# A change to a kernel

A Trainium2 kernel in raw Bass. Each change is traced through the code before it is run; then its result is given, and at the end why.

## The inputs

From the reference program:

~~~python
kernel_name = 'mk_adj_ffn_d2_adj_r2_3c74ca'
~~~

The reference program's inputs, by name, type and shape:

~~~text
x: float32 [128, 64, 128]
adj: int32 [128, 64, 64]
nodemask: float32 [128, 64]
L0_gnn_weight: float32 [3, 128, 128]
L0_gnn_w_ih: float32 [384, 128]
L0_gnn_w_hh: float32 [384, 128]
L0_gnn_b_ih: float32 [384]
L0_gnn_b_hh: float32 [384]
L0_ffn_Wg: float32 [8, 128]
L0_ffn_bg: float32 [8]
L0_ffn_W1: float32 [8, 512, 128]
L0_ffn_b1: float32 [8, 512]
L0_ffn_W2: float32 [8, 128, 512]
L0_ffn_b2: float32 [8, 128]
L1_gnn_W_fwd: float32 [128, 128]
L1_gnn_W_bwd: float32 [128, 128]
L1_gnn_W_loop: float32 [128, 128]
L1_gnn_Wg_fwd: float32 [128, 128]
L1_gnn_Wg_bwd: float32 [128, 128]
L1_gnn_Wg_loop: float32 [128, 128]
L1_gnn_b_fwd: float32 [39, 128]
L1_gnn_b_bwd: float32 [39, 128]
L1_gnn_b_loop: float32 [1, 128]
L1_gnn_bg_fwd: float32 [39, 128]
L1_gnn_bg_bwd: float32 [39, 128]
L1_gnn_bg_loop: float32 [1, 128]
L1_ffn_Wr: float32 [128, 8]
L1_ffn_br: float32 [8]
L1_ffn_ln_g: float32 [8, 128]
L1_ffn_ln_b: float32 [8, 128]
L1_ffn_W1: float32 [8, 128, 512]
L1_ffn_b1: float32 [8, 512]
L1_ffn_W2: float32 [8, 512, 128]
L1_ffn_b2: float32 [8, 128]
~~~

## The kernel

This version passes the check below. Parts that the changes do not touch are left out, as marked.

~~~python
from contextlib import ExitStack
import concourse.bass as bass
from concourse import mybir
F32 = mybir.dt.float32
F16 = mybir.dt.float16
I32 = mybir.dt.int32
ALU = mybir.AluOpType
ACT = mybir.ActivationFunctionType
AX_X = mybir.AxisListType.X
P = 128
NODES = 64
E = 8
HID = 512
CH = HID // P
LAYERS = 3
QUAD = 4
GT = 4
# ... lines 18 to 23 stand in the diff
PS = AS * WS
EPS = 1e-5
BIG = 3.0e38
def flat(ap):
    return ap.rearrange("p a b -> p (a b)")
def wait_from(eng, sem, value):
    if not isinstance(value, int) or value > 0:
        eng.wait_ge(sem, value)
def turns(eng, n, step):
    step(0)
    with eng.Fori(1, n) as i:
        step(i)
def program(nc, ins, out):
    TOK = ins["x"].shape[0] * NODES
    NT = TOK // P
# ... lines 39 to 60 stand in the diff
        ones = sb("ones", [P, P], F16)
        ones16 = sb("ones16", [1, P], F16)
        hold = sb("hold", [P, 1], F32)
        mhalf = sb("mhalf", [P, GT], F32)
# ... lines 65 to 70 stand in the diff
        gru_b = sb("gru_b", [P, 5], F32)
        b2rows = sb("b2rows", [1, 2, 2, E * P], F16)
        relbias = sb("relbias", [1, 2, 2 * P], F16)
        gate_b = sb("gate_b", [P, 2, E], F32)
        S = sb("S", [P, NT, E], F32)
        prob = sb("prob", [P, 2, NT], F32)
        pos = sb("pos", [P, 2, NT], I32)
# ... lines 78 to 81 left out
        banks = [ctx.enter_context(nc.psum_tensor(f"bank{i}", [P, 512], F32)) for i in range(8)]
        dma_sems = [ctx.enter_context(nc.semaphore(f"indexed{i}")) for i in range(8)]
        zeroed = ctx.enter_context(nc.semaphore("slots_zeroed"))
        phase(nc, setup, ins, locals())
        phase(nc, first_norm, locals())
# ... lines 87 to 97 stand in the diff
    had = list(nc.free_semaphores)
    run(nc, *args)
    used = sorted(had[:had.index(nc.free_semaphores[0])])
    if not used:
        return
    with nc.Block() as block:
        @block.gpsimd
        def _(pool):
            first = used[0]
            for a, b in zip(used, used[1:] + [None]):
                if b != a + 1:
                    pool.sem_clear(range(first, a + 1))
                    first = b
def setup(nc, ins, k):
    X, ADJ, MASK = k["X"], k["ADJ"], k["MASK"]
    banks, VT, NT, NBLK = k["banks"], k["VT"], k["NT"], k["NBLK"]
    ident, identf = k["ident"], k["identf"]
    with ExitStack() as ctx:
        def sb(name, shape, dt):
            return ctx.enter_context(nc.sbuf_tensor(name, shape, dt))
        def sem(name):
            return ctx.enter_context(nc.semaphore(name))
        V = sb("V", [P, P], F32)
        SM = sb("SM", [P, 15, P], F32)
        ST = sb("ST", [P, 12, P], F32)
        b2f = sb("b2f", [1, 2, E * P], F32)
# ... lines 124 to 142 stand in the diff
                sp.dma_start(dst, src).then_inc(loaded, 16)
                nsmall[0] += 16
            rows = lambda a: a.rearrange("e (c p) -> (e c) p", p=P)
            small(V[0:32, :], rows(ins["L0_ffn_b1"]))
# ... lines 147 to 163 left out
            small(gbf[:, 0, :], ins["L0_ffn_bg"].rearrange("(a e) -> a e", a=1).to_broadcast([P, E]))
            small(gbf[:, 1, :], ins["L1_ffn_br"].rearrange("(a e) -> a e", a=1).to_broadcast([P, E]))
            sp.dma_start(X[:, :, :], k["x_v"]).then_inc(x_loaded, 16)
            sp.wait_ge(x_loaded, 16)
# ... lines 168 to 174 stand in the diff
            pool.memset(k["ones"][:, :], 1.0)
# ... lines 176 to 181 stand in the diff
            pool.affine_select(out=k["before"][:, :], in_=k["before"][:, :], compare_op=ALU.is_ge, fill=1.0,
                               base=0, pattern=[[-1, P]], channel_multiplier=1).then_inc(consts, 1)
            for e in range(E):
                pool.memset(k["revidx"][:, e:e + 1], float(E - e)).then_inc(pchain, 1)
            pool.memset(MASK[:, :, :], 0.0).then_inc(mask_zero, 1)
# ... lines 187 to 196 stand in the diff
            pe.wait_ge(loaded, NSMALL)
            pe.wait_ge(vchain, 1)
            pe.transpose(banks[0][:, 0:k["NV"]], V[0:k["NV"], :], identf[0:k["NV"], 0:k["NV"]]).then_inc(small_ps, 1)
# ... lines 200 to 211 left out
        def _(dve):
            done = [0]
# ... lines 214 to 252 left out
            for h in range(2):
                part = slice(h * NODES, (h + 1) * NODES)
                dve.tensor_scalar(MASK[part, :, part], ADJ[part, :, :], 0, None, ALU.not_equal)
def tile_of(buf, t):
    return flat(buf[:, bass.ds(t, 1), :])
def tiles_of(buf, t, n):
    return buf[:, bass.ds(t, n), :]
def passes(pe, out, lhs, rhs, start, stop):
    pe.matmul(out, lhs(0), rhs(0), start=start, stop=False, skip_group_check=True)
    pe.matmul(out, lhs(0), rhs(1), start=False, stop=False, skip_group_check=True)
    return pe.matmul(out, lhs(1), rhs(0), start=False, stop=stop, skip_group_check=True)
# ... lines 264 to 289 left out
    def step(s, j):
        for d, do in stages:
            if not isinstance(s, int) or 0 <= s - d < n:
                do(s - d, (j - d) % ring)
# ... lines 294 to 301 left out
def first_norm(nc, k):
    X, ROWS, NG = k["X"], k["ROWS"], k["NG"]
    with ExitStack() as ctx:
        def sb(name, shape):
            return [ctx.enter_context(nc.sbuf_tensor(f"n_{name}{p}", shape, F32)) for p in range(2)]
        norm, st, mv, rstd = sb("norm", [P, GT, P]), sb("st", [P, GT, 6]), sb("mv", [P, GT, 2]), sb("rstd", [P, GT])
        lns = [ctx.enter_context(nc.semaphore("n_" + n)) for n in ("stats", "aggr", "var", "rstd", "norm")]
        hi, lo = (ctx.enter_context(nc.semaphore("n_" + n)) for n in ("hi", "lo"))
        block = ctx.enter_context(nc.Block())
        @block.vector
        def _(dve):
            def stats(g, p):
                part_norm(dve, k, lambda q: tile_of(X, GT * g + q), st[p], mv[p], lns, g + 1)
            def norms(g, p):
                wait_from(dve, hi, g - 1)
                finish_norm(dve, lambda q: tile_of(X, GT * g + q), lambda q: norm[p][:, q, :], mv[p], rstd[p], lns, g + 1)
            def los(g, p):
                dve.wait_ge(hi, g + 1)
                rows = tiles_of(ROWS, GT * g, GT)
                lo_part(dve, rows[:, :, P:2 * P], norm[p][:, :, :], rows[:, :, 0:P]).then_inc(lo, 1)
            staggered(dve, NG, 2, [(0, stats), (2, los), (1, norms)])
        @block.scalar
        def _(act):
            def his(g, p):
                act.wait_ge(lns[4], g + 1)
                act.activation(tiles_of(ROWS, GT * g, GT)[:, :, 0:P], norm[p][:, :, :], ACT.Copy, scale=AS).then_inc(hi, 1)
            staggered(act, NG, 2, [(0, his)])
        @block.gpsimd
        def _(pool):
            staggered(pool, NG, 2, [(0, lambda g, p: root(pool, k, mv[p], rstd[p], lns, g + 1))])
def gated_graph(nc, k):
    X, MASK, ROWS, WHH, WIH = k["X"], k["MASK"], k["ROWS"], k["WHH"], k["WIH"]
    ident, gru_b, banks = k["ident"], k["gru_b"], k["banks"]
    QUADS = k["NG"] // QUAD
    PER = LAYERS * QUAD
    with ExitStack() as ctx:
        def sb(name, shape, dt):
            return ctx.enter_context(nc.sbuf_tensor(name, shape, dt))
        def sem(name):
            return ctx.enter_context(nc.semaphore("a_" + name))
# ... lines 342 to 344 left out
        H = [sb(f"a_H{p}", [P, GW], F32) for p in four]
        two = range(2)
# ... lines 347 to 350 left out
        N = [sb(f"a_N{j}", [P, GW], F32) for j in two]
# ... lines 352 to 355 left out
        agg_ps, agg_hi, agg_lo, r_ps, z_ps, n_ps, r_sb, z_sb, y_sb = (
            sem(n) for n in ("agg_ps", "agg_hi", "agg_lo", "r_ps", "z_ps", "n_ps", "r_sb", "z_sb", "y_sb"))
        t1, t2, n_sb, u_sb, zh_sb, h_new, h_hi, h_lo = (
            sem(n) for n in ("t1", "t2", "n_sb", "u_sb", "zh_sb", "h_new", "h_hi", "h_lo"))
        tok_ps, tok_sb = sem("tok_ps"), sem("tok_sb")
# ... lines 361 to 364 left out
        def quads(eng, step):
            def quad(it):
                for s in range(PER):
                    step(PER * it + s, it, s // QUAD, s % QUAD)
            turns(eng, QUADS, quad)
        def has(m):
# ... lines 371 to 376 stand in the diff
                wait_from(pe, r_sb, n)
                passes(pe, BR[:, :], lambda s: WHH[:, s, 0:P], lambda s: hT[p][:, s, :], True, False)
                wait_from(pe, t1, n)
                passes(pe, BH[:, :], lambda s: WHH[:, s, 2 * P:], lambda s: hT[p][:, s, :], True, True)
                wait_from(pe, y_sb, n)
# ... lines 382 to 399 left out
            def turn_over(dst, p):
                for s in range(2):
                    for q in range(GT):
                        i = pe.transpose(dst[:, s, q * P:(q + 1) * P], hT[p][:, s, q * P:(q + 1) * P], ident[:, :])
                return i
# ... lines 405 to 468 left out
            def step(m, it, l, p):
                if l:
                    back(2 * QUAD * it + QUAD * (l - 1) + p + 1, p)
                else:
                    begin(QUAD * it + p, p)
                if has(m - 2):
                    new(m - 2, p % 2)
                act.wait_ge(agg_ps, m + 1)
                act.activation(agg[p % 2][:, 0, :], AG[p % 2][:, :], ACT.Copy).then_inc(agg_hi, 1)
                if has(m - 2):
                    hi(m - 2, (p - 2) % QUAD)
                if has(m - 1):
                    gates(m - 1, (p - 1) % 2)
# ... lines 482 to 515 left out
            def lo(n, p):
                dve.wait_ge(h_hi, n + 1)
                dve.tensor_tensor(hT[p][:, 1, :], H[p][:, :], hT[p][:, 0, :], ALU.subtract).then_inc(h_lo, 1)
            def step(m, it, l, p):
                if l == 0:
                    if has(m - PER):
                        end(QUAD * (it - 1) + p, p)
                    begin(QUAD * it + p, p)
                if has(m - 2):
                    state(m - 2, p % 2, (p - 2) % QUAD)
                dve.wait_ge(agg_hi, m + 1)
                dve.tensor_tensor(agg[p % 2][:, 1, :], AG[p % 2][:, :], agg[p % 2][:, 0, :], ALU.subtract)\
                    .then_inc(agg_lo, 1)
                if has(m - 2):
                    lo(m - 2, (p - 2) % QUAD)
                if has(m - 1):
                    inner(m - 1, (p - 1) % 2)
# ... lines 533 to 541 left out
        def _(pool):
            def step(m, it, l, p):
                if l == 0:
                    pool.wait_ge(start_H, QUAD * it + p + 1)
                pool.wait_ge(z_sb, m + 1)
                pool.tensor_tensor(Z[p % 2][:, :], Z[p % 2][:, :], H[p][:, :], ALU.mult).then_inc(zh_sb, 1)
            quads(pool, step)
def router(nc, k):
    X, ROWS, S, WGATE, NG, ident, banks = k["X"], k["ROWS"], k["S"], k["WGATE"], k["NG"], k["ident"], k["banks"]
    with ExitStack() as ctx:
        def sb(name, shape, dt=F32):
            return [ctx.enter_context(nc.sbuf_tensor(f"s_{name}{p}", shape, dt)) for p in range(2)]
        def sem(name):
            return ctx.enter_context(nc.semaphore("s_" + name))
        norm, st, mv, rstd = sb("norm", [P, GT, P]), sb("st", [P, GT, 6]), sb("mv", [P, GT, 2]), sb("rstd", [P, GT])
        xT = sb("xT", [P, 2, GW], F16)
        lns = [sem(n) for n in ("stats", "aggr", "var", "rstd", "norm")]
        hi, lo, t_ps, hi_T, lo_T, s_ps, score = (sem(n) for n in ("hi", "lo", "t_ps", "hi_T", "lo_T", "s_ps", "score"))
        TB, SC = banks[0:4], banks[4:6]
        block = ctx.enter_context(nc.Block())
        @block.vector
        def _(dve):
# ... lines 564 to 568 left out
            def los(g, p):
                dve.wait_ge(hi, g + 1)
                rows = tiles_of(ROWS, GT * g, GT)
# ... lines 572 to 578 left out
        def _(act):
            def his(g, p):
                act.wait_ge(lns[4], g + 1)
                act.activation(tiles_of(ROWS, GT * g, GT)[:, :, 0:P], norm[p][:, :, :], ACT.Copy, scale=AS).then_inc(hi, 1)
            def turned(g, p):
                act.wait_ge(t_ps, g + 1)
                wait_from(act, s_ps, g - 1)
                for s in range(2):
                    act.activation(xT[p][:, s, :], TB[2 * p + s][:, :], ACT.Copy).then_inc(hi_T, 1)
            staggered(act, NG, 2, [(2, turned), (0, his)])
# ... lines 589 to 608 left out
        def _(pool):
            staggered(pool, NG, 2, [(0, lambda g, p: root(pool, k, mv[p], rstd[p], lns, g + 1))])
def route(nc, k, tag):
    S, prob, pos, owner, revidx, banks = k["S"], k["prob"], k["pos"], k["owner"], k["revidx"], k["banks"]
    NT, NBLK = k["NT"], k["NBLK"]
    with ExitStack() as ctx:
        def sb(name, shape, dt):
            return ctx.enter_context(nc.sbuf_tensor("r" + tag + name, shape, dt))
        def sem(name):
            return ctx.enter_context(nc.semaphore("r" + tag + name))
        top = [sb(f"top{c}", [P, NT], F32) for c in range(2)]
        who = sb("who", [P, NT], F32)
# ... lines 621 to 627 left out
        full = sb("full", [P, E, 16 * 4], F32)
# ... lines 629 to 633 left out
        chain, picked, ranked, iota_done, weighed = (sem(n) for n in ("chain", "picked", "ranked", "iota", "weighed"))
        MAXB = NT * P // BLK
        block = ctx.enter_context(nc.Block())
        @block.gpsimd
# ... lines 638 to 643 stand in the diff
            def link(i):
                done[0] += 1
                i.then_inc(chain, 1)
                dve.wait_ge(chain, done[0])
# ... lines 648 to 700 left out
        def _(pe):
            pe.wait_ge(picked, 1)
            pe.matmul(banks[0][:, 0:NT * E], k["before"][:, :], flat(both[:, :, :]), start=True, stop=True)\
                .then_inc(ranked, 1)
            pe.matmul(banks[1][:, 0:NT * E], k["ones"][:, :], flat(both[:, :, :]), start=True, stop=True)\
                .then_inc(ranked, 1)
        @block.scalar
        def _(act):
# ... lines 709 to 728 stand in the diff
                sp.dma_start(w[:, :, :].rearrange("p s n -> p (s n)"), k["kept"][n]).then_inc(back, 16)
            sp.wait_ge(back, 32)
def scatter_weights(nc, ins, k, sent):
    W1, W2, VT, MASK, ADJ, banks, ident, NT = (k[n] for n in ("W1", "W2", "VT", "MASK", "ADJ", "banks", "ident", "NT"))
    with ExitStack() as ctx:
        def sb(name, shape, dt):
            return ctx.enter_context(nc.sbuf_tensor("w_" + name, shape, dt))
        def sem(name):
            return ctx.enter_context(nc.semaphore("w_" + name))
        N = E * HID
        stage = [sb(f"stage{m}", [P, N], F32) for m in range(2)]
        SPL = sb("SPL", [P, 2, N], F16)
        G = SPL[:, :, :].rearrange("p s n -> p (s n)").bitcast(F32)
        H = N // 2
        OUT = sb("OUT", [P, 2, H], F16)
        few = OUT[:, :, :].rearrange("p s n -> p (s n)")[:, 0:NT * NODES]
# ... lines 745 to 762 stand in the diff
                         ins["L0_ffn_W1"].rearrange("e (c p) d -> p (e c) d", p=P)).then_inc(loaded[0], 16)
            sp.dma_start(stage[1][:, :].rearrange("p (e h) -> p e h", e=E),
                         ins["L0_ffn_W2"].rearrange("e d h -> d e h")).then_inc(loaded[1], 16)
            sp.wait_ge(lo, 1)
            sp.dma_start(stage[0][:, :].rearrange("p (e h) -> p e h", e=E),
                         ins["L1_ffn_W1"].rearrange("e d h -> d e h")).then_inc(loaded[0], 16)
            sp.wait_ge(lo, 2)
            sp.dma_start(stage[1][:, :].rearrange("p (n d) -> p n d", d=P),
                         ins["L1_ffn_W2"].rearrange("e (c p) d -> p (e c) d", p=P)).then_inc(loaded[1], 16)
            for c in range(4):
                sp.wait_ge(lo2, c + 1)
                sp.dma_start(k["kept"][c // 2].rearrange("p (s n) -> p s n", s=2)[:, :, c % 2 * H:(c % 2 + 1) * H],
                             OUT[:, :, :]).then_inc(stored, 16)
# ... lines 776 to 782 stand in the diff
                    act.wait_ge(t_ps, 16)
                act.activation(SPL[:, 0, :], stage[m][:, :], ACT.Copy, scale=WS).then_inc(hi, 1)
                for b in range(16 * m, 16 * m + 16):
                    act.wait_ge(t_ps, b + 1)
                    act.activation(W[:, b // 8 % 2, (b % 8) * 512:(b % 8 + 1) * 512],
                                   banks[4 + b % 4][:, 0:256].bitcast(F16), ACT.Copy).then_inc(t_sb, 1)
# ... lines 789 to 797 left out
        def _(pe):
            for b in range(32):
                if b % 8 == 0:
                    pe.wait_ge(lo, 1 + b // 16)
# ... lines 802 to 809 left out
            for n in range(E * CH):
                i = pe.matmul(banks[0][:, n:n + 1], stage[0][:, n * P:(n + 1) * P],
                              VT[:, k["C_LNB"] + n // CH:k["C_LNB"] + n // CH + 1], start=True, stop=True)
# ... lines 813 to 823 stand in the diff
                    lambda: dve.tensor_tensor(few, few, few, ALU.mult),
                    lambda: dve.tensor_scalar(few, few, 400.0, None, ALU.is_lt))):
                step().then_inc(chain, 1)
                dve.wait_ge(chain, n + 1)
            dve.tensor_reduce(cnt[:, :], few, AX_X, ALU.add).then_inc(counted, 1)
            for m in range(2):
                dve.wait_ge(hi, m + 1)
                part(SPL[:, 1, :], stage[m][:, :], SPL[:, 0, :]).then_inc(lo, 1)
# ... lines 832 to 840 left out
            for c in range(4):
                dve.wait_ge(hi2, c + 1)
                part(OUT[:, 1, :], half_of(c), OUT[:, 0, :]).then_inc(lo2, 1)
            dve.wait_ge(b_ps, 1)
            dve.tensor_tensor(VT[:, k["C_B1B"]:k["C_B1B"] + E * CH], VT[:, k["C_B1B"]:k["C_B1B"] + E * CH],
# ... lines 846 to 899 stand in the diff
                pe.wait_ge(x_loaded[j], 16 * (i + 1))
# ... lines 901 to 926 stand in the diff
                return pe.value_load(owner[0:1, bass.ds(b, 1)], min_val=0, max_val=E - 1)
            turn_over(0, 0, 0)
            up(0, 0, who(0))
# ... lines 930 to 938 stand in the diff
        def _(act):
            def step(b, j, i):
                e = act.value_load(owner[0:1, bass.ds(b, 1)], min_val=0, max_val=E - 1)
                wait_from(act, y_ps, b - RING + 1)
                def hidden(c):
                    act.wait_ge(h_ps, 4 * b + c + 1)
                    wait_from(act, h_lo, 4 * b + c - 3)
                    act.activation(hf[c][:, :], HB[c][:, :], func, bias=VT[:, bass.ds(e * CH + b1_col + c, 1)],
# ... lines 947 to 953 stand in the diff
                    hi(c - 1)
                hi(CH - 1)
            rounds(act, step)
        @block.vector
        def _(dve):
# ... lines 959 to 968 stand in the diff
                if c == 2:
                    turned(1, 1)
                lo(0, 0, c)
# ... lines 972 to 995 stand in the diff
    with ExitStack() as ctx:
        def sb(name, shape, dt):
            return ctx.enter_context(nc.sbuf_tensor("c_" + name, shape, dt))
# ... lines 999 to 1005 stand in the diff
        sg = [sb(f"sg{p}", [P, GT, P], F32) for p in two]
        norm_c, rl = [sb("norm_c", [P, GT, P], F32)] * 2, [sb("rl", [P, GT, P], F32)] * 2
        tok_b, vs = [sb("tok_b", [P, 2, GT, P], F16)] * 2, [sb("vs", [P, 2, GT, P], F16)] * 2
# ... lines 1009 to 1018 left out
        VG = SIG
        VS = sb("VS", [P, 2, 2, P], F16)
# ... lines 1021 to 1027 stand in the diff
            sem(n) for n in ("hi_a", "lo_a", "a_ps", "a_sb", "v_ps", "sg_sb", "val_sb", "v_hi", "v_lo",
                             "rel_ps", "rel_sb", "x_rel"))
        hi_b, lo_b, b_ps, b_sb, score_ps, score, hi_c, lo_c = (
            sem(n) for n in ("hi_b", "lo_b", "b_ps", "b_sb", "score_ps", "score", "hi_c", "lo_c"))
        (rv_set, rows_packed, g_zero, g_clip, g_ps, g_at, g_hg_ps, g_hg, g_bias, g_sum, g_sig, g_val, g_hi, g_ops,
         g_used) = (sem("g_" + n) for n in ("rv", "packed", "zero", "clip", "ps", "at", "hgps", "hg", "bias", "sum",
# ... lines 1034 to 1036 left out
        TAh, TBh = halves(TA), halves(TBk)
# ... lines 1038 to 1040 left out
        def if_general(eng):
            n = eng.value_load(k["general"][0:1, 0:1], min_val=0, max_val=NT * P * NODES)
            return eng.If(n > 0)
        block = ctx.enter_context(nc.Block())
        @block.gpsimd
        def _(pool):
# ... lines 1047 to 1083 stand in the diff
                for s in range(2):
                    for q in range(GT):
                        i = pe.transpose(dst[:, s, q * P:(q + 1) * P], src[:, s, q, :], ident[:, :])
                return i
            def turn_a(g, p):
                pe.wait_ge(lo_a, g + 1)
                turn_over(TAh, tok_a[p]).then_inc(a_ps, 1)
# ... lines 1091 to 1148 left out
        def _(act):
# ... lines 1150 to 1181 left out
            def turned_b(g, p):
                act.wait_ge(b_ps, g + 1)
                wait_from(act, score_ps, g)
                act.activation(flat(xT_b[p][:, :, :]), flat(TBh), ACT.Copy).then_inc(b_sb, 1)
# ... lines 1186 to 1188 left out
                    .then_inc(hi_c, 1)
            staggered(act, NG, 2, [(2, relu), (1, sig), (0, his_a), (1, v_his), (0, turned_a), (1, general),
                                   (2, his_b), (2, turned_b), (2, his_c)])
# ... lines 1192 to 1198 stand in the diff
                for v in two:
                    dve.wait_ge(sg_sb, 2 * g + v + 1)
                    dve.scalar_tensor_tensor(out=val[p][:, 2 * v:2 * v + 2, :], in0=Vv[v][:, :, 0, :], scalar=1 / AS,
# ... lines 1202 to 1205 left out
            def sums(g, p):
                xg = flat(tiles_of(X, GT * g, GT))
                dve.wait_ge(rel_sb, g + 1)
                dve.tensor_tensor(xg, xg, flat(rl[p][:, :, :]), ALU.add).then_inc(x_rel, 1)
# ... lines 1210 to 1219 left out
            def general(g, p):
                with if_general(dve):
# ... lines 1222 to 1224 left out
                    for h in two:
                        part = slice(h * NODES, (h + 1) * NODES)
# ... lines 1227 to 1268 left out
            def los_c(g, p):
                dve.wait_ge(hi_c, g + 1)
                rows = tiles_of(ROWS, GT * g, GT)
                lo_part(dve, rows[:, :, P:2 * P], norm_c[p][:, :, :], rows[:, :, 0:P]).then_inc(lo_c, 1)
            def scores(g, p):
                dve.wait_ge(score_ps, g + 1)
                dve.tensor_tensor(tiles_of(S, GT * g, GT), SC[:, 0:GT * E].rearrange("p (q e) -> p q e", e=E),
                                  k["gate_b"][:, 1:2, :].to_broadcast([P, GT, E]), ALU.add).then_inc(score, 1)
            staggered(dve, NG, 2, [(0, mixture), (1, values), (0, norms_a), (2, sums), (0, los_a), (1, v_los),
                                   (1, general), (2, norms_b), (3, los_c), (2, los_b), (2, norms_c), (3, scores)])
def combine(nc, k):
    NG, X = k["NG"], k["X"]
    RG = 4
# ... lines 1282 to 1314 stand in the diff
    import concourse.bacc as _bacc
    from concourse import mybir as _mybir
# ... lines 1317 to 1325 left out
    shape = inputs["x"].shape
# ... lines 1327 to 1330 left out
~~~

## The check

Each version is built for the chip and then run in the instruction-level simulator with its race detector on. The run must end, and the outputs must be finite and agree with the reference within bounds. A version can fail by a data race, a semaphore race, a deadlock, NaN or inf, wrong values, a read of memory that it has not written, or a refusal by the build. The simulator fills memory that was never written with NaN and refuses most reads of bytes that still belong to an earlier tile.

## Change 1, to the kernel above

~~~diff
--- before.py
+++ after.py
@@ -18,6 +18,8 @@
 GW = GT * P
 BLK = 512
 RING = 3
+XRING = 6
+ROW = 2 * P + 4
 RELS = 39
 AS = 16.0
 WS = 64.0
@@ -39,22 +41,23 @@
     NG = NT // GT
     NBLK = 2 * TOK // BLK + E - 1
     NBLK += -NBLK % RING
-    NZERO = NBLK * BLK // (2 * P)
     x_v = ins["x"].rearrange("(t g) n d -> (g n) t d", g=2)
     out_v = out.rearrange("(t g) n d -> (g n) t d", g=2)
     adj_v = ins["adj"].rearrange("(t g) s n -> (g s) t n", g=2)
     with ExitStack() as ctx:
         def sb(name, shape, dt, c=ctx):
             return c.enter_context(nc.sbuf_tensor(name, shape, dt))
-        slots = nc.dram_tensor("slots", [NBLK * BLK, 2 * P], F16).ap()
+        slots = [nc.dram_tensor(f"slots{m}", [NBLK * BLK, ROW // 2], I32).ap() for m in range(2)]
         kept = [nc.dram_tensor(f"kept{m}", [P, 2 * E * HID], F16).ap() for m in range(2)]
-        results = nc.dram_tensor("results", [NBLK * BLK, P], F32).ap()
+        results = [nc.dram_tensor(f"results{m}", [2 * TOK, P], F32).ap() for m in range(2)]
         X = sb("X", [P, NT, P], F32)
         ADJ = sb("ADJ", [P, NT, NODES], I32)
         MASK = sb("MASK", [P, NT, P], F16)
         W1 = sb("W1", [P, 2, E * HID], F16)
         W2 = sb("W2", [P, 2, E * CH * P], F16)
-        ROWS = sb("ROWS", [P, NT, 2 * P], F16)
+        EMPTY = W1[:, 0, 0:GT * ROW].rearrange("p (r c) -> p r c", r=GT)
+        ROWS32 = sb("ROWS", [P, NT, ROW // 2], I32)
+        ROWS = ROWS32[:, :, :].bitcast(F16)
         ident = sb("ident", [P, P], F16)
         identf = sb("identf", [P, P], F32)
         before = sb("before", [P, P], F16)
@@ -65,6 +68,7 @@
         revidx = sb("revidx", [P, E], F32)
         WHH = sb("WHH", [P, 2, 3 * P], F16)
         WIH = sb("WIH", [P, LAYERS, 2, 3 * P], F16)
+        dest = WIH[:, 1, 0, 0:2 * NT].bitcast(I32)
         WREL = sb("WREL", [P, 3, 2, 2 * P], F16)
         WGATE = sb("WGATE", [P, 2, 2, E], F16)
         VT = sb("VT", [P, 96], F32)
@@ -87,11 +91,11 @@
         phase(nc, gated_graph, locals())
         phase(nc, router, locals())
         phase(nc, route, locals(), "1")
-        phase(nc, scatter_weights, ins, locals(), dma_sems[0])
+        phase(nc, scatter_weights, ins, locals(), dma_sems[0:2])
         phase(nc, experts, locals(), "1", ACT.Relu, C_B1A, 0)
         phase(nc, relational, ins, locals())
         phase(nc, route, locals(), "2")
-        phase(nc, scatter_reload, locals(), dma_sems[1])
+        phase(nc, scatter_reload, locals(), dma_sems[2:4])
         phase(nc, experts, locals(), "2", ACT.Gelu, C_B1B, 1)
         combine(nc, locals())
 def phase(nc, run, *args):
@@ -124,19 +128,17 @@
         rbf = sb("rbf", [1, 2 * P], F32)
         wr = sb("wr", [P, E], F32)
         gbf = sb("gbf", [P, 2, E], F32)
-        zero = k["W1"][:, 0, 0:4 * P]
         prod = sb("prod", [P, 6, 3 * P], F32)
         loaded = sem("small_loaded")
         x_loaded = sem("x_loaded")
         adj_loaded = sem("adj_loaded")
-        zeroed = k["zeroed"]
         consts = sem("consts")
         pchain, vchain = sem("pool_chain"), sem("dve_chain")
         small_ps, small_sb = sem("small_ps"), sem("small_sb")
         mask_zero = sem("mask_zero")
         nsmall = [0]
         block = ctx.enter_context(nc.Block())
-        slots = k["slots"]
+        EMPTY = k["EMPTY"]
         @block.sync
         def _(sp):
             def small(dst, src):
@@ -168,7 +170,7 @@
         NSMALL = nsmall[0]
         @block.gpsimd
         def _(pool):
-            pool.memset(zero, 0.0).then_inc(pchain, 1)
+            pool.memset(EMPTY[:, :, :], 0.0).then_inc(pchain, 1)
             pool.memset(ident[:, :], 0.0).then_inc(pchain, 1)
             pool.memset(identf[:, :], 0.0).then_inc(pchain, 1)
             pool.memset(k["before"][:, :], 0.0).then_inc(pchain, 1)
@@ -176,6 +178,8 @@
             pool.memset(k["mhalf"][:, :], -0.5)
             pool.memset(k["ones16"][:, :], AS).then_inc(consts, 1)
             pool.wait_ge(pchain, 4)
+            pool.iota(EMPTY[:, :, 2 * P:2 * P + 2].bitcast(I32), pattern=[[1, GT], [1, 1]], base=2 * NT * P,
+                      channel_multiplier=GT)
             for m in (ident, identf):
                 pool.affine_select(out=m[:, :], in_=m[:, :], compare_op=ALU.not_equal, fill=1.0, base=0,
                                    pattern=[[-1, P]], channel_multiplier=1).then_inc(consts, 1)
@@ -187,10 +191,6 @@
         @block.scalar
         def _(act):
             act.dma_start(ADJ[:, :, :], k["adj_v"]).then_inc(adj_loaded, 16)
-            act.wait_ge(pchain, 1)
-            zrows = slots.rearrange("(n p r) c -> n p (r c)", p=P, r=2)
-            for n in range(zrows.shape[0]):
-                act.dma_start(zrows[n], zero).then_inc(zeroed, 16)
         @block.tensor
         def _(pe):
             pe.wait_ge(consts, 4)
@@ -371,6 +371,12 @@
             return not isinstance(m, int) or m >= 0
         LAST = PER * QUADS
         block = ctx.enter_context(nc.Block())
+        @block.sync
+        def _(sp):
+            for slots in k["slots"]:
+                rows = slots.rearrange("(n p r) c -> n p (r c)", p=P, r=GT)
+                for n in range(k["NBLK"]):
+                    sp.dma_start(rows[n], flat(k["EMPTY"][:, :, :]).bitcast(I32)).then_inc(k["zeroed"], 16)
         @block.tensor
         def _(pe):
             def h_parts(n, p):
@@ -638,6 +644,7 @@
         def _(pool):
             pool.iota(steps[:, :], pattern=[[1, 2 * NBLK]], base=0, channel_multiplier=0,
                       allow_small_or_imprecise_dtypes=True).then_inc(iota_done, 1)
+            pool.iota(k["dest"], pattern=[[P, NT]], base=0, channel_multiplier=1)
         @block.vector
         def _(dve):
             done = [0]
@@ -709,20 +716,42 @@
             act.wait_ge(picked, 2)
             act.activation(prob[:, 0, :], gap[:, :], ACT.Sigmoid, scale=1 / PS)
             act.activation(prob[:, 1, :], gap[:, :], ACT.Sigmoid, scale=-1 / PS)
-def send_rows(pool, k, sent):
-    for t in range(k["NT"]):
-        for c in range(2):
-            pool.indirect_dma_start(
-                out=k["slots"], out_offset=bass.IndirectOffsetOnAxis(ap=k["pos"][:, c, t:t + 1], axis=0),
-                in_=k["ROWS"][:, t, :], in_offset=None).then_inc(sent, 16)
-    pool.wait_ge(sent, 32 * k["NT"])
+def label_rows(dve, k, c, h, labelled):
+    NT = k["NT"]
+    part = slice(h * NT // 2, (h + 1) * NT // 2)
+    ids = k["ROWS32"][:, part, P:P + 1]
+    shares = k["ROWS32"][:, part, P + 1:P + 2].bitcast(F32)
+    one = lambda a: a.rearrange("p (t o) -> p t o", o=1)
+    dve.tensor_scalar(ids, one(k["dest"][:, part]), c * NT * P, None, ALU.add)
+    dve.tensor_copy(shares, one(k["prob"][:, c, part])).then_inc(labelled, 1)
+def label_all(dve, k, labelled, sent):
+    for h in range(2):
+        label_rows(dve, k, 0, h, labelled)
+    for h in range(2):
+        dve.wait_ge(sent[h], 16 * (k["NT"] // 2))
+        label_rows(dve, k, 1, h, labelled)
+def send_rows(pool, k, slots, labelled, sent):
+    H = k["NT"] // 2
+    for c in range(2):
+        for h in range(2):
+            pool.wait_ge(labelled, 2 * c + h + 1)
+            for t in range(h * H, (h + 1) * H):
+                pool.indirect_dma_start(
+                    out=slots, out_offset=bass.IndirectOffsetOnAxis(ap=k["pos"][:, c, t:t + 1], axis=0),
+                    in_=k["ROWS32"][:, t, :], in_offset=None).then_inc(sent[h], 16)
+    for h in range(2):
+        pool.wait_ge(sent[h], 32 * H)
 def scatter_reload(nc, k, sent):
     with ExitStack() as ctx:
         back = ctx.enter_context(nc.semaphore("weights_back"))
+        labelled = ctx.enter_context(nc.semaphore("labelled2"))
         block = ctx.enter_context(nc.Block())
         @block.gpsimd
         def _(pool):
-            send_rows(pool, k, sent)
+            send_rows(pool, k, k["slots"][1], labelled, sent)
+        @block.vector
+        def _(dve):
+            label_all(dve, k, labelled, sent)
         @block.sync
         def _(sp):
             for n, w in enumerate((k["W1"], k["W2"])):
@@ -745,18 +774,18 @@
         def half_of(c):
             return (G, stage[1][:, :])[c // 2][:, c % 2 * H:(c % 2 + 1) * H]
         cnt = sb("cnt", [P, 1], F32)
-        onesf = sb("ones", [P, P], F32)
+        onesf = k["WIH"][:, 0, 0, 0:2 * P].bitcast(F32)
         loaded = [sem(f"loaded{m}") for m in range(2)]
-        stored = sem("stored")
+        stored, labelled = sem("stored"), sem("labelled")
         (hi, lo, t_ps, t_sb, gained, hi2, lo2, b_ps, b_new, chain, ones_set, counted, total) = (
             sem(n) for n in ("hi", "lo", "t_ps", "t_sb", "gained", "hi2", "lo2", "b_ps", "b_new", "chain",
                              "ones_set", "counted", "total"))
         block = ctx.enter_context(nc.Block())
         @block.gpsimd
         def _(pool):
-            pool.memset(onesf[:, :], 1.0).then_inc(ones_set, 1)
-            pool.wait_ge(k["zeroed"], k["NZERO"] * 16)
-            send_rows(pool, k, sent)
+            pool.memset(onesf, 1.0).then_inc(ones_set, 1)
+            pool.wait_ge(k["zeroed"], 2 * k["NBLK"] * 16)
+            send_rows(pool, k, k["slots"][0], labelled, sent)
         @block.sync
         def _(sp):
             sp.dma_start(stage[0][:, :].rearrange("p (n d) -> p n d", d=P),
@@ -776,7 +805,6 @@
             sp.wait_ge(stored, 64)
         @block.scalar
         def _(act):
-            act.wait_ge(k["zeroed"], k["NZERO"] * 16)
             for m, W in enumerate((W1, W2)):
                 act.wait_ge(loaded[m], 16)
                 if m:
@@ -813,11 +841,13 @@
             i.then_inc(b_ps, 1)
             pe.wait_ge(ones_set, 1)
             pe.wait_ge(counted, 1)
-            pe.matmul(banks[1][:, 0:1], onesf[:, :], cnt[:, :], start=True, stop=True).then_inc(total, 1)
+            pe.matmul(banks[1][:, 0:1], onesf, cnt[:, :], start=True, stop=True).then_inc(total, 1)
         @block.vector
         def _(dve):
             def part(out, src, first):
                 return dve.scalar_tensor_tensor(out=out, in0=src, scalar=WS, in1=first, op0=ALU.mult, op1=ALU.subtract)
+            for h in range(2):
+                label_rows(dve, k, 0, h, labelled)
             for n, step in enumerate((
                     lambda: dve.tensor_scalar(few, flat(ADJ[:, :, :]), 1, RELS + 2, ALU.max, ALU.min),
                     lambda: dve.tensor_scalar(few, few, 21.0, None, ALU.subtract),
@@ -846,54 +876,69 @@
                               banks[0][:, 0:E * CH], ALU.add).then_inc(b_new, 1)
             dve.wait_ge(total, 1)
             dve.tensor_copy(k["general"][:, :], banks[1][:, 0:1])
+            for h in range(2):
+                dve.wait_ge(sent[h], 16 * (NT // 2))
+                label_rows(dve, k, 1, h, labelled)
 def experts(nc, k, tag, func, b1_col, m):
     W1, W2, VT, b2rows, owner, banks, ident = (k[n] for n in ("W1", "W2", "VT", "b2rows", "owner", "banks", "ident"))
     NBLK = k["NBLK"]
-    x_rows = k["slots"].rearrange("(b p r) c -> p b (r c)", p=P, r=BLK // P)
-    y_rows = k["results"].rearrange("(b p r) c -> p b (r c)", p=P, r=BLK // P)
+    x_rows = k["slots"][m].rearrange("(b p r) c -> p b (r c)", p=P, r=BLK // P)
     with ExitStack() as ctx:
         def sb(name, shape, dt):
             return ctx.enter_context(nc.sbuf_tensor("e" + tag + name, shape, dt))
         def sem(name):
             return ctx.enter_context(nc.semaphore("e" + tag + name))
         ring = range(RING)
-        xs = [sb(f"xs{j}", [P, GT, 2, P], F16) for j in ring]
+        six = range(XRING)
+        xr = [k["ROWS32"][:, GT * j:GT * (j + 1), :] for j in six]
+        xs = [k["ROWS"][:, GT * j:GT * (j + 1), :] for j in six]
         xT = [sb(f"xT{j}", [P, 2, BLK], F16) for j in ring]
         hf = [sb(f"hf{c}", [P, BLK], F32) for c in range(CH)]
         hs = [sb(f"hs{j}", [P, 2, CH, BLK], F16) for j in ring]
         ys = [sb(f"ys{j}", [P, BLK], F32) for j in ring]
-        x_loaded = [sem(f"x_loaded{j}") for j in ring]
+        x_loaded = [sem(f"x_loaded{j}") for j in six]
         y_stored = [sem(f"y_stored{j}") for j in ring]
         xT_ps, xT_sb, h_ps, h_f32, h_hi, h_lo, y_ps, y_sb = (
             sem(n) for n in ("xT_ps", "xT_sb", "h_ps", "h_f32", "h_hi", "h_lo", "y_ps", "y_sb"))
         HB, TB, YB = banks[0:4], banks[4], banks[5:8]
         TBh = TB[:, :].bitcast(F16).rearrange("p (s n) -> p s n", s=2)
         def rounds(eng, step):
-            for j in ring:
+            whole = NBLK // XRING - 1
+            for j in six:
                 step(j, j, 0)
-            with eng.Fori(1, NBLK // RING - 1) as i:
-                for j in ring:
-                    step(RING * i + j, j, i)
-            for j in ring:
-                step(NBLK - RING + j, j, NBLK // RING - 1)
+            with eng.Fori(1, whole) as i:
+                for j in six:
+                    step(XRING * i + j, j, i)
+            for b in range(whole * XRING, NBLK):
+                step(b, b % XRING, b // XRING)
+        def uses(j, i):
+            return XRING // RING * i + j // RING
         last = lambda b: isinstance(b, int) and b == NBLK - 1
         block = ctx.enter_context(nc.Block())
         @block.sync
         def _(sp):
             def load(b, j):
-                sp.dma_start(xs[j][:, :, :, :].rearrange("p r s d -> p (r s d)"),
+                sp.dma_start(flat(xr[j]),
                              flat(x_rows[:, bass.ds(b, 1), :])).then_inc(x_loaded[j], 16)
-            for j in ring:
+            for j in six:
                 load(j, j)
             def step(b, j, i):
-                if not (isinstance(b, int) and b + RING >= NBLK):
-                    sp.wait_ge(xT_ps, b + 1)
-                    load(b + RING, j)
-                sp.wait_ge(y_sb, b + 1)
-                sp.dma_start(flat(y_rows[:, bass.ds(b, 1), :]), ys[j][:, :]).then_inc(y_stored[j], 16)
+                if not (isinstance(b, int) and b + XRING >= NBLK):
+                    sp.wait_ge(y_stored[j % RING], 16 * GT * (uses(j, i) + 1))
+                    load(b + XRING, j)
             rounds(sp, step)
+        @block.gpsimd
+        def _(pool):
+            for b in range(NBLK):
+                pool.wait_ge(y_sb, b + 1)
+                for q in range(GT):
+                    pool.indirect_dma_start(
+                        out=k["results"][m],
+                        out_offset=bass.IndirectOffsetOnAxis(ap=xr[b % XRING][:, q, P:P + 1], axis=0),
+                        in_=ys[b % RING][:, q * P:(q + 1) * P], in_offset=None, bounds_check=2 * k["NT"] * P - 1,
+                        oob_is_err=False).then_inc(y_stored[b % RING], 16)
             for j in ring:
-                sp.wait_ge(y_stored[j], 16 * (NBLK // RING))
+                pool.wait_ge(y_stored[j], 16 * GT * (NBLK // RING))
         @block.tensor
         def _(pe):
             def turn_over(b, j, i):
@@ -901,26 +946,26 @@
                 wait_from(pe, xT_sb, b)
                 for s in range(2):
                     for q in range(GT):
-                        t = pe.transpose(TBh[:, s, q * P:(q + 1) * P], xs[j][:, q, s, :], ident[:, :])
+                        t = pe.transpose(TBh[:, s, q * P:(q + 1) * P], xs[j][:, q, s * P:(s + 1) * P], ident[:, :])
                 t.then_inc(xT_ps, 1)
             def up(b, j, e):
                 pe.wait_ge(xT_sb, b + 1)
                 for c in range(CH):
                     wait_from(pe, h_f32, 4 * b + c - 3)
                     passes(pe, HB[c][:, :], lambda s: W1[:, s, bass.ds(e * HID + c * P, P)],
-                           lambda s: xT[j][:, s, :], True, True).then_inc(h_ps, 1)
+                           lambda s: xT[j % RING][:, s, :], True, True).then_inc(h_ps, 1)
             def down(b, j, e):
                 wait_from(pe, y_sb, b - RING + 1)
                 for q in range(GT):
-                    o = YB[j][:, q * P:(q + 1) * P]
+                    o = YB[j % RING][:, q * P:(q + 1) * P]
                     for s in range(2):
                         pe.matmul(o, k["ones16"][:, :], b2rows[:, m, s, bass.ds(e * P, P)],
                                   start=(q == 0 and s == 0), stop=False, skip_group_check=True)
                 pe.wait_ge(h_lo, 4 * b + 4)
                 for q in range(GT):
-                    o = YB[j][:, q * P:(q + 1) * P]
+                    o = YB[j % RING][:, q * P:(q + 1) * P]
                     for c in range(CH):
-                        t = passes(pe, o, lambda s: hs[j][:, s, c, q * P:(q + 1) * P],
+                        t = passes(pe, o, lambda s: hs[j % RING][:, s, c, q * P:(q + 1) * P],
                                    lambda s: W2[:, s, bass.ds(e * HID + c * P, P)], False, c == CH - 1)
                 t.then_inc(y_ps, 1)
             def who(b):
@@ -930,9 +975,9 @@
             turn_over(1, 1, 0)
             def step(b, j, i):
                 if not last(b):
-                    up(b + 1, (j + 1) % RING, who(b + 1))
+                    up(b + 1, (j + 1) % XRING, who(b + 1))
                 if not (isinstance(b, int) and b >= NBLK - 2):
-                    turn_over(b + 2, (j + 2) % RING, i + (j + 2) // RING)
+                    turn_over(b + 2, (j + 2) % XRING, i + (j + 2) // XRING)
                 down(b, j, who(b))
             rounds(pe, step)
         @block.scalar
@@ -947,7 +992,7 @@
                                    scale=1 / PS).then_inc(h_f32, 1)
                 def hi(c):
                     act.wait_ge(h_f32, 4 * b + c + 1)
-                    act.activation(hs[j][:, 0, c, :], hf[c][:, :], ACT.Copy, scale=AS).then_inc(h_hi, 1)
+                    act.activation(hs[j % RING][:, 0, c, :], hf[c][:, :], ACT.Copy, scale=AS).then_inc(h_hi, 1)
                 hidden(0)
                 for c in range(1, CH):
                     hidden(c)
@@ -959,10 +1004,10 @@
             def turned(b, j):
                 dve.wait_ge(xT_ps, b + 1)
                 wait_from(dve, h_ps, 4 * (b - RING + 1))
-                dve.tensor_copy(flat(xT[j][:, :, :]), flat(TBh)).then_inc(xT_sb, 1)
+                dve.tensor_copy(flat(xT[j % RING][:, :, :]), flat(TBh)).then_inc(xT_sb, 1)
             def lo(b, j, c):
                 dve.wait_ge(h_hi, 4 * b + c + 1)
-                dve.scalar_tensor_tensor(out=hs[j][:, 1, c, :], in0=hf[c][:, :], scalar=AS, in1=hs[j][:, 0, c, :],
+                dve.scalar_tensor_tensor(out=hs[j % RING][:, 1, c, :], in0=hf[c][:, :], scalar=AS, in1=hs[j % RING][:, 0, c, :],
                                          op0=ALU.mult, op1=ALU.subtract).then_inc(h_lo, 1)
             turned(0, 0)
             for c in range(CH):
@@ -972,24 +1017,25 @@
             def step(b, j, i):
                 for c in range(CH):
                     if c == 2 and not (isinstance(b, int) and b >= NBLK - 2):
-                        turned(b + 2, (j + 2) % RING)
+                        turned(b + 2, (j + 2) % XRING)
                     if not last(b):
-                        lo(b + 1, (j + 1) % RING, c)
+                        lo(b + 1, (j + 1) % XRING, c)
                 dve.wait_ge(y_ps, b + 1)
-                wait_from(dve, y_stored[j], i * 16)
-                dve.tensor_scalar(ys[j][:, :], YB[j][:, :], 1 / PS, None, ALU.mult).then_inc(y_sb, 1)
+                wait_from(dve, y_stored[j % RING], 16 * GT * uses(j, i))
+                for q in range(GT):
+                    t = dve.tensor_scalar(ys[j % RING][:, q * P:(q + 1) * P], YB[j % RING][:, q * P:(q + 1) * P],
+                                          xr[j][:, q, P + 1:P + 2].bitcast(F32), 1 / PS, ALU.mult, ALU.mult)
+                t.then_inc(y_sb, 1)
             rounds(dve, step)
 def mix(dve, k, G, t0, sem_half, sem_full, n):
+    xg = flat(tiles_of(k["X"], t0, GT))
     for c, done in ((0, sem_half), (1, sem_full)):
-        for q in range(GT):
-            x = tile_of(k["X"], t0 + q)
-            i = dve.scalar_tensor_tensor(out=x, in0=G[c][:, q, :], scalar=k["prob"][:, c, bass.ds(t0 + q, 1)], in1=x,
-                                         op0=ALU.mult, op1=ALU.add)
-        i.then_inc(done, 1)
+        dve.tensor_tensor(xg, xg, flat(G[:, c, :, :]), ALU.add).then_inc(done, 1)
         dve.wait_ge(done, n)
-def gather(pool, k, t, c, dst, sem):
-    pool.indirect_dma_start(out=dst, out_offset=None, in_=k["results"],
-                            in_offset=bass.IndirectOffsetOnAxis(ap=k["pos"][:, c, t:t + 1], axis=0)).then_inc(sem, 16)
+def fetch(sp, k, m, g, G, sem):
+    rows = k["results"][m].rearrange("(c t p) d -> p c t d", c=2, p=P)
+    for c in range(2):
+        sp.dma_start(G[:, c, :, :], rows[:, c, bass.ds(GT * g, GT), :]).then_inc(sem, 16)
 def relational(nc, ins, k):
     X, MASK, ADJ, ROWS, WREL, WGATE, S = (k[n] for n in ("X", "MASK", "ADJ", "ROWS", "WREL", "WGATE", "S"))
     ident, banks, NG, NT = k["ident"], k["banks"], k["NG"], k["NT"]
@@ -999,7 +1045,7 @@
         def sem(name):
             return ctx.enter_context(nc.semaphore("c_" + name))
         two = range(2)
-        G = [[sb(f"G{p}{c}", [P, GT, P], F32) for c in two] for p in two]
+        G = [sb(f"G{p}", [P, 2, GT, P], F32) for p in two]
         norm_a, norm_b = ([sb(f"norm_{n}{p}", [P, GT, P], F32) for p in two] for n in "ab")
         tok_a = [sb(f"tok_a{p}", [P, 2, GT, P], F16) for p in two]
         xT_a = [sb(f"xT_a{p}", [P, 2, GW], F16) for p in two]
@@ -1021,7 +1067,7 @@
         HOT = sb("HOT", [P, 2, P], F16)
         RV = sb("RV", [P, RELS], F32)
         relrows = nc.dram_tensor("relrows", [RELS, 4 * P], F32).ap()
-        gathered = k["dma_sems"][2:4]
+        gathered = [sem(f"fetched{p}") for p in two]
         half, full = sem("half"), sem("full")
         ln_a, ln_b, ln_c = ([sem(n + a) for n in ("stats", "aggr", "var", "rstd", "norm")] for a in "abc")
         hi_a, lo_a, a_ps, a_sb, v_ps, sg_sb, val_sb, v_hi, v_lo, rel_ps, rel_sb, x_rel = (
@@ -1047,37 +1093,29 @@
             for r in range(RELS):
                 i = pool.memset(RV[:, r:r + 1], float(r + 2))
             i.then_inc(rv_set, 1)
-            def fetch(g, tiles):
-                if g < NG:
-                    if g >= 2:
-                        pool.wait_ge(full, g - 1)
-                    for q in tiles:
-                        for c in two:
-                            gather(pool, k, GT * g + q, c, G[g % 2][c][:, q, :], gathered[g % 2])
-            fetch(0, range(GT))
-            fetch(1, range(GT))
             for s in range(NG + 2):
                 if s < NG:
                     root(pool, k, mv[0][s % 2], rstd[0][s % 2], ln_a, s + 1)
                 if s >= 2:
                     root(pool, k, mv[1][s % 2], rstd[1][s % 2], ln_b, s - 1)
-                fetch(s + 2, range(2))
-                if s >= 2:
                     root(pool, k, mv[2][s % 2], rstd[2][s % 2], ln_c, s - 1)
-                fetch(s + 2, range(2, GT))
         @block.sync
         def _(sp):
             for n, name in enumerate(("b_fwd", "bg_fwd", "b_bwd", "bg_bwd")):
                 sp.dma_start(relrows[:, n * P:(n + 1) * P], ins["L1_gnn_" + name]).then_inc(rows_packed, 16)
+            for g in two:
+                fetch(sp, k, 0, g, G[g], gathered[g])
             sp.wait_ge(rows_packed, 64)
-            with if_general(sp):
-                def group(g):
+            for g in range(NG):
+                with if_general(sp):
                     def rel(r):
                         wait_from(sp, g_used, (g * RELS + r) * GT)
                         sp.dma_start(BB[:, :, :, :].rearrange("p a b c -> p (a b c)"),
                                      relrows[bass.ds(r, 1), :].to_broadcast([P, 4 * P])).then_inc(g_bias, 16)
                     turns(sp, RELS, rel)
-                turns(sp, NG, group)
+                if g + 2 < NG:
+                    sp.wait_ge(full, g + 1)
+                    fetch(sp, k, 0, g + 2, G[g % 2], gathered[g % 2])
         @block.tensor
         def _(pe):
             def turn_over(dst, src):
@@ -1192,7 +1230,7 @@
         @block.vector
         def _(dve):
             def mixture(g, p):
-                dve.wait_ge(gathered[p], 64 * (g - p) + 128)
+                dve.wait_ge(gathered[p], 16 * (g - p) + 32)
                 mix(dve, k, G[p], GT * g, half, full, g + 1)
                 part_norm(dve, k, xs_of(g), st[0][p], mv[0][p], ln_a, g + 1)
             def values(g, p):
@@ -1282,33 +1320,31 @@
     with ExitStack() as ctx:
         def sem(name):
             return ctx.enter_context(nc.semaphore("d_" + name))
-        G = [[ctx.enter_context(nc.sbuf_tensor(f"d_G{p}{c}", [P, GT, P], F32)) for c in range(2)] for p in range(RG)]
-        gathered = k["dma_sems"][4:4 + RG]
+        G = [ctx.enter_context(nc.sbuf_tensor(f"d_G{p}", [P, 2, GT, P], F32)) for p in range(RG)]
+        fetched = [sem(f"fetched{p}") for p in range(RG)]
         half, full, stored = sem("half"), sem("full"), sem("stored")
         block = ctx.enter_context(nc.Block())
-        @block.gpsimd
-        def _(pool):
+        @block.sync
+        def _(sp):
             for g in range(NG):
                 if g >= RG:
-                    pool.wait_ge(full, g - RG + 1)
-                for q in range(GT):
-                    for c in range(2):
-                        gather(pool, k, GT * g + q, c, G[g % RG][c][:, q, :], gathered[g % RG])
+                    sp.wait_ge(full, g - RG + 1)
+                fetch(sp, k, 1, g, G[g % RG], fetched[g % RG])
         @block.vector
         def _(dve):
             def four(it):
                 for p in range(RG):
                     g = RG * it + p
-                    dve.wait_ge(gathered[p], 16 * 2 * GT * (it + 1))
+                    dve.wait_ge(fetched[p], 32 * (it + 1))
                     mix(dve, k, G[p], GT * g, half, full, g + 1)
             turns(dve, NG // RG, four)
-        @block.sync
-        def _(sp):
+        @block.scalar
+        def _(act):
             def group(g):
-                sp.wait_ge(full, g + 1)
-                sp.dma_start(k["out_v"][:, bass.ds(GT * g, GT), :], tiles_of(X, GT * g, GT)).then_inc(stored, 16)
-            turns(sp, NG, group)
-            sp.wait_ge(stored, 16 * NG)
+                act.wait_ge(full, g + 1)
+                act.dma_start(k["out_v"][:, bass.ds(GT * g, GT), :], tiles_of(X, GT * g, GT)).then_inc(stored, 16)
+            turns(act, NG, group)
+            act.wait_ge(stored, 16 * NG)
 _UNUSED = ("nodemask",)
 def kernel(**inputs):
     import numpy as _np
~~~

### Trace

1. Inventory of the diff, in order.
- Constants: XRING 6, ROW 260.
- `program`: NZERO goes. `slots` becomes two I32 DRAM tensors [NBLK*512, 130], and `results` two of [2*TOK, 128]. EMPTY views W1[:, 0, 0:1040], ROWS is an F16 view of ROWS32, and `dest` views WIH layer 1.
- Phases: `dma_sems[0:2]` and `[2:4]` replace single semaphores.
- `setup`: EMPTY is cleared and labelled by iota. The zero DMAs leave the Activation queue.
- `gated_graph`: SP issues 2*NBLK DMAs from EMPTY.
- `route`: iota of `dest`.
- `label_rows`, `label_all`, `send_rows`, `scatter_reload`: new id and share words, semaphores `labelled` and `sent[h]`.
- `scatter_weights`: `onesf` views WIH layer 0. Pool waits for zeroed, and act's zeroed wait is removed.
- `experts`: six input slots inside ROWS, results scattered by Pool.
- `mix`, `fetch`, `relational`, `combine`: plain loads on SP, stores on ACT.

2. Size and space. `few` holds NT*64 elements inside OUT's 4096, so NT is at most 64. At NT=64, TOK=8192 and NBLK=32+7=39, already a multiple of 3. ROWS grows by 8 bytes per tile, 512 in all. In `scatter_weights` the 512-byte `onesf` is dropped, so that phase grows by zero. `experts` loses three xs buffers of 2 KiB. The relational total cannot be formed from the printed lines; its growth is 512 bytes.

3. EMPTY. `pool.memset(EMPTY...)` is one of four pchain increments, and `pool.wait_ge(pchain, 4)` precedes the iota. Column 256:258 as I32 gives [P, 4, 1], matching pattern [[1,4],[1,1]]. The values are 2*NT*P + 4p + r, from 16384 up, while the later `bounds_check` is 16383. Padding rows are therefore skipped. Shapes: 1040 F16 are 520 I32, and one DRAM row group is 4*130=520. Each DMA covers 512 rows, so NBLK DMAs fill a slots tensor and 2*NBLK*16 is the exact total.

4. Who waits for those fills? They read W1 and write slots. Before the change, both Pool and act waited in `scatter_weights`. After it, Pool has `pool.wait_ge(k["zeroed"], 2 * k["NBLK"] * 16)` before `send_rows`, which closes the DRAM side for slots[0] and slots[1]. The SBUF side is different: act writes W1 for m=0, b=0 with `act.activation(W[:, b // 8 % 2, (b % 8) * 512:...]`. That is W1[:, 0, 0:512], inside EMPTY; b=1 and b=2 reach columns 512..1535, covering the rest.

5. Does anything else order that write after the fills' reads? Act waits `loaded[0]`, then `t_ps >= 1`. PE's t_ps follows `pe.wait_ge(lo, 1)`, DVE's lo follows `hi`, and act's hi follows loaded[0]. The DVE steps before lo are the labels of copy 0 and the count chain, neither waiting on `sent`. `ones_set` is incremented by Pool before its zeroed wait. No edge from zeroed reaches act. The Block ends between phases close instruction streams; the printed phases wait explicitly for their own DMAs (`sp.wait_ge(stored, 64)`, `sp.wait_ge(back, 32)`), and `gated_graph`'s SP block has no such wait.

6. One possible rescue: the fills and the stage[0] load are both issued by SP, and act waits for that load. The Trainium skill's DMA page says completion is not FIFO per issuing engine; its stronger statement is that a semaphore write follows earlier writes of the same SDMA engine. For a 128-partition load with k=16 that can cover the silicon. How the simulator's detector treats one queue is not shown. In terms of waits, the W1 reads and act's write are unordered. Some left-out lines of `scatter_weights` belong to act and PE, but no printed line supplies the edge.

7. Labels. DVE makes labelled 1, 2 for copy 0, and Pool sends 32 DMAs per half, so sent[0] reaches 512. DVE waits 16*(NT/2)=512, then rewrites the half and makes labelled 3. Pool's copy-1 DMAs of that half need labelled 3, so the sent counts cannot mix. The final wait of 32*H=1024 fits. `dest` lies in layer 1 of WIH and `onesf` in layer 0: disjoint, and `gated_graph` is finished with both. Ids reach 16383, exact in FP32.

8. Expert loop, NBLK=39: whole=5, prologue b=0..5, loop i=1..4 with b=6..29, tail 30..38 with j=b%6. uses(j,i)=2i+j//3 equals b//3. For b=0, SP waits y_stored[0] >= 64 before loading block 6 into slot 0; for b=9 (j=3, i=1), 64*4=256. DVE for b=3 waits 64 before rewriting ys[0], so block 3 cannot increment before block 0 is complete. Tail loads are 36, 37, 38 from b=30, 31, 32. The last Pool wait is 64*13=832, four DMAs for each of 13 blocks. PE needs block b+2 while loads stand up to six ahead, so no cycle forms.

9. Operands. DVE reads YB in PSUM with one SBUF pointer scalar and an immediate, writing SBUF FP32. The share word arrives with the row load that PE awaited, and xT_ps orders DVE behind it. Pool reads the id only after y_sb. SP overwrites the slot only after y_stored. ROWS is free by then, since `send_rows` waits for everything. The factor prob/PS once, then plain adds in `mix`, gives the same sum.

10. Fetch. Row c*NT*P + t*128 + p matches `dest` plus c*NT*P. `relational` waits 16*(g-p)+32: 32 for g=0, 64 for g=2. SP refetches G[g%2] after full >= g+1. The general branch for g needs mixture g+1, whose data was fetched at the end of iteration g-1 or initially, so it does not stall. `combine` waits 32*(it+1), two DMAs per trip, and refills after full; ACT stores end in a wait of 16*NG.

11. Weighing. Labels, ring counts, scatter targets and fetches hold. What remains is the removed act wait: 78 DMAs read W1 under `zeroed`, and act overwrites those columns with no wait leading back to that semaphore. The only doubt is whether shared SP issue counts as order. The forecast is a data race on W1 between the EMPTY fills and the first weight evacuation.

Verdict before the run: it fails with a data race (chance of passing: 42 in 100).

### Result

The version passed the check. It also gave the right result on a Trainium2 chip.

## Why change 1 passed

A near version produced NaN or inf:

~~~text
NonfiniteError: ROWS has 6 nan elements, 0.018028846153846156%
~~~

From that version to this one (the hunks that bear on the fault; 5 others are left out):

~~~diff
--- before.py
+++ after.py
@@ -48,7 +48,7 @@
         def sb(name, shape, dt, c=ctx):
             return c.enter_context(nc.sbuf_tensor(name, shape, dt))
-        slots = [nc.dram_tensor(f"slots{m}", [NBLK * BLK, ROW], F16).ap() for m in range(2)]
+        slots = [nc.dram_tensor(f"slots{m}", [NBLK * BLK, ROW // 2], I32).ap() for m in range(2)]
         kept = [nc.dram_tensor(f"kept{m}", [P, 2 * E * HID], F16).ap() for m in range(2)]
-        results = [nc.dram_tensor(f"results{m}", [2 * TOK + BLK, P], F32).ap() for m in range(2)]
+        results = [nc.dram_tensor(f"results{m}", [2 * TOK, P], F32).ap() for m in range(2)]
         X = sb("X", [P, NT, P], F32)
         ADJ = sb("ADJ", [P, NT, NODES], I32)
@@ -57,5 +57,6 @@
         W2 = sb("W2", [P, 2, E * CH * P], F16)
         EMPTY = W1[:, 0, 0:GT * ROW].rearrange("p (r c) -> p r c", r=GT)
-        ROWS = sb("ROWS", [P, NT, ROW], F16)
+        ROWS32 = sb("ROWS", [P, NT, ROW // 2], I32)
+        ROWS = ROWS32[:, :, :].bitcast(F16)
         ident = sb("ident", [P, P], F16)
         identf = sb("identf", [P, P], F32)
@@ -719,6 +720,6 @@
     NT = k["NT"]
     part = slice(h * NT // 2, (h + 1) * NT // 2)
-    ids = k["ROWS"][:, part, 2 * P:2 * P + 2].bitcast(I32)
-    shares = k["ROWS"][:, part, 2 * P + 2:2 * P + 4].bitcast(F32)
+    ids = k["ROWS32"][:, part, P:P + 1]
+    shares = k["ROWS32"][:, part, P + 1:P + 2].bitcast(F32)
     one = lambda a: a.rearrange("p (t o) -> p t o", o=1)
     dve.tensor_scalar(ids, one(k["dest"][:, part]), c * NT * P, None, ALU.add)
@@ -738,5 +739,5 @@
                 pool.indirect_dma_start(
                     out=slots, out_offset=bass.IndirectOffsetOnAxis(ap=k["pos"][:, c, t:t + 1], axis=0),
-                    in_=k["ROWS"][:, t, :], in_offset=None).then_inc(sent[h], 16)
+                    in_=k["ROWS32"][:, t, :], in_offset=None).then_inc(sent[h], 16)
     for h in range(2):
         pool.wait_ge(sent[h], 32 * H)
@@ -917,5 +919,5 @@
         def _(sp):
             def load(b, j):
-                sp.dma_start(xs[j][:, :, :].rearrange("p r c -> p (r c)"),
+                sp.dma_start(flat(xr[j]),
                              flat(x_rows[:, bass.ds(b, 1), :])).then_inc(x_loaded[j], 16)
             for j in six:
~~~

Each row now carries an id and a FP32 share behind its 256 halves. Their bits travel as integers here: `ROWS32 = sb("ROWS", [P, NT, ROW // 2], I32)`, the I32 `slots` and `in_=k["ROWS32"][:, t, :]` ensure this.

The near version sent the same bytes as F16, and a half of a FP32 word can be an F16 NaN pattern. Its message fits one tile's send: 6 / 0.00018028846 = 33280 = 128 * 260 elements, the size of `ROWS[:, t, :]`. With NT at most 64, ids stay at or below 16383 (0x3FFF), and the upper half of a share between 0 and 1 is at most 0x3F80. Neither is a NaN pattern, so the six are likely low halves of shares. About 3% of random halves are NaN, roughly four in 128. The rule, that a float-typed tensor is tested for nonfinite values, comes from the message. The near version's chip result was not run.

The W1 overwrite is also covered on the chip. SP issues the fills before the `stage[0]` load, both over 128 partitions. The DMA page gives k = 16 for that shape and says a semaphore write lands after every earlier write of its SDMA engine. Act waits for `loaded[0]`, so the fills have by then read W1.

The trace in hindsight. The forecast was wrong. Step 11 named a race on W1 although step 6 already held the closing rule, left as "can cover the silicon". Step 11 asked only for a wait on `zeroed` and did not finish the check. The fills and the `stage[0]` load come from SP with 128 partitions outermost, so all 16 engines' increments of `loaded[0]` follow the fills' writes. `act.wait_ge(loaded[m], 16)` is then the edge. Step 6 was therefore wrong to call the W1 reads and act's write unordered in terms of waits, and to say that no printed line supplies the edge. Step 5's "No edge from zeroed reaches act" is true but is not the question, since the edge runs through `loaded[0]`.

No step asked under which dtype the id and share words are moved. Steps 7 and 9 followed their values and order only. The I32 declarations with `bitcast(F32)` in `label_rows` showed where mixed bits lay, and the stated check rejects NaN.

The slot counts of step 8, the fetch counts of step 10 and the byte counts of step 2 recount correctly.

To carry over. Where a change packs FP32 or integer words into rows of halves, check the dtype under which every DMA moves them. Before calling a DMA's source overwritten too early, check whether a later DMA of the same queue, spread over the same 16 engines, is awaited.
